# Two graph layers, mixture-of-experts feed-forward blocks and an LSTM over tokens

A Trainium2 kernel in raw Bass, and a series of changes to it. Each change is traced through the code, then its result is given.

The kernel first runs `spectrum`, where 62 reflection steps on `M`, a 128 by 64 tile, pass between the tensor engine, which fills `ps[1]` and `ps[2]`, and the vector engine, which updates `M`. Most layers then sweep over 16 groups of four token tiles held in `X`, with two buffers for most stages and the eight PSUM banks shared out anew in each layer. Every engine has its own instruction stream, and counting semaphores order them: each compute producer adds 1, each DMA adds 16, and in the loops a consumer waits for a count computed from the step or group index. Most dependent instructions on the vector engine go through `Chain`, which adds 1 to a semaphore, waits for its own count, and subtracts the total again in `reset()`.

## The kernel

This version passes the check below. Parts that the changes do not touch are left out, as marked.

~~~python
from contextlib import ExitStack
import concourse.bass as bass
from concourse import mybir
F32 = mybir.dt.float32
ALU = mybir.AluOpType
ACT = mybir.ActivationFunctionType
AX = mybir.AxisListType
ds = bass.ds
P = 128
N = 64
D = 128
B = 128
TILES = B * N // P
GT = 4
GROUPS = TILES // GT
GC = GT * P
HID = 512
C = HID // P
E = 8
EPS = 1e-5
SKIPS = 4
GATES = 4
BIAS_ROWS = SKIPS * GATES + E * C + C + 1
STEPS = N - 2
HALF = N // 2
SECT = 64
PASSES = 4
KU = 9
class Shared:
    pass
class Chain:
    def __init__(self, eng, sem):
        self.eng, self.sem, self.n = eng, sem, 0
    def __call__(self, ins):
        ins.then_inc(self.sem, 1)
        self.n += 1
        self.eng.wait_ge(self.sem, self.n)
    def reset(self):
        if self.n:
            self.eng.sem_inc(self.sem, -self.n)
        self.n = 0
def sweep(eng, step, last=GROUPS):
# ... lines 43 to 53 left out
def spectrum(nc, k, sem, A, loads, x_tok):
    with ExitStack() as own:
        def sb(name, shape):
            return own.enter_context(nc.sbuf_tensor("h_" + name, shape, F32))
        stepm, imp = sb("stepm", [P, P]), sb("imp", [P, P])
        M = sb("M", [P, N])
# ... lines 60 to 66 left out
        DD, EE, PV, RV = (sb(n, [P, N, 2]) for n in ("DD", "EE", "PV", "RV"))
        tw = sb("tw", [P, 2])
        G, oh, af, ab, zf, zb, z = (sb(n, [P, N]) for n in ("G", "oh", "af", "ab", "zf", "zb", "z"))
        YT, QT = sb("YT", [N, P]), sb("QT", [N, P])
# ... lines 71 to 81 left out
        def _(sp):
            for h in range(2):
                sp.dma_start(A[:, h * N:(h + 1) * N], loads["adj"]).then_inc(s_in, 16)
            count = 0
            for dst, src in loads["rows"](rows, rows2):
                sp.dma_start(dst, src).then_inc(s_rows, 16)
            for dst, src in loads["raw"](raw):
                sp.dma_start(dst, src).then_inc(s_raw, 16)
            for q in range(4):
                r = slice(q * TILES // 4, (q + 1) * TILES // 4)
                sp.dma_start(k.X[:, r, :], x_tok[:, r, :]).then_inc(s_load, 16)
                count += 1
            sp.wait_ge(s_zero, 2)
            for dst, src in loads["rest"]:
                sp.dma_start(dst, src).then_inc(s_load, 16)
                count += 1
            sp.wait_ge(s_load, 16 * count)
        @block.gpsimd
        def _(pool):
            pool.memset(ident[:, :], 0.0).then_inc(gch, 1)
            pool.memset(ones[:, :], 1.0).then_inc(s_const, 1)
            pool.memset(stepm[:, 0:64], 0.0).then_inc(s_const, 1)
            pool.memset(stepm[:, 64:128], 1.0).then_inc(s_const, 1)
            pool.memset(imp[:, :], 0.0).then_inc(gch, 1)
            pool.iota(iot[:, :], pattern=[[1, SECT]], base=1, channel_multiplier=0,
                      allow_small_or_imprecise_dtypes=True).then_inc(s_const, 1)
            pool.iota(c['jcol'][:, :], pattern=[[0, 1]], base=0, channel_multiplier=1,
                      allow_small_or_imprecise_dtypes=True).then_inc(s_const, 1)
            pool.wait_ge(gch, 2)
            pool.affine_select(out=ident[:, :], in_=ident[:, :], compare_op=ALU.not_equal, fill=1.0, base=0,
                               pattern=[[-1, P]], channel_multiplier=1).then_inc(gch, 1)
            pool.memset(imp[:, 64:65], 1.0).then_inc(s_const, 1)
            pool.wait_ge(gch, 3)
            pool.memset(BDU[:, :], 0.0).then_inc(s_const, 1)
            pool.memset(BDUT[:, :], 0.0).then_inc(s_const, 1)
            pool.memset(BDAT[:, :], 0.0).then_inc(s_const, 1)
            for e in range(E):
                pool.memset(k.prio[:, e:e + 1], float(E - e)).then_inc(s_const, 1)
            pool.wait_ge(s_const, 9 + E)
            pool.memset(k.b_dn0[:, :, :], 0.0).then_inc(s_zero, 1)
            pool.memset(k.b_dn1[:, :, :], 0.0).then_inc(s_zero, 1)
            pool.sem_inc(s_row, 1)
            with pool.Fori(0, STEPS // 2) as i:
                for u in range(2):
                    pool.wait_ge(s_row, i * 2 + u + 1)
                    pool.tensor_copy(ebuf[u][:, :], ident[0:N, ds(i * 2 + u, 1)].to_broadcast([N, P])).then_inc(s_eb, 1)
            pool.wait_ge(s_row, STEPS + 1)
            pool.tensor_copy(ebuf[0][:, :], ident[0:N, STEPS:STEPS + 1].to_broadcast([N, P])).then_inc(s_eb, 1)
            pool.wait_ge(s_rows, 16 * 5)
            pool.tensor_tensor(rows[0:SKIPS * GATES, :], rows[0:SKIPS * GATES, :], rows2[:, :], ALU.add).then_inc(s_sum, 1)
        @block.scalar
        def _(act):
            act.wait_ge(s_at, 1)
            act.wait_ge(s_const, 9)
            act.activation(BDAT[0:N, 0:N], ps[0][0:N, 0:N], ACT.Copy).then_inc(s_at_sb, 1)
            act.activation(BDAT[N:P, N:P], ps[0][N:P, 0:N], ACT.Copy).then_inc(s_at_sb, 1)
            act.wait_ge(s_rowsum, 1)
            act.activation(k.adjsum[:, :].rearrange("p (r t) -> p r t", t=N),
                           ps[6][0:1, None, 0:N].to_broadcast([1, GC // N, N]), ACT.Copy).then_inc(s_at_sb, 1)
            act.wait_ge(s_sq, 1)
            act.activation(T2[:, :], T1[:, :], ACT.Sqrt).then_inc(s_sqd, 1)
            with act.Fori(0, STEPS) as i:
                act.wait_ge(s_sq, i + 2)
                act.activation(c['nrm'][:, :], c['s2'][:, :], ACT.Sqrt).then_inc(s_sqd, 1)
            act.wait_ge(s_bias, 1)
            act.activation(k.bias_cols[:, :], ps[7][:, 0:BIAS_ROWS], ACT.Copy).then_inc(s_kept, 1)
            for n in range(2 * SKIPS):
                act.wait_ge(s_turn, n + 1)
                dst = (k.w_ihT, k.w_hhT)[n // SKIPS]
                w = (n % SKIPS) * GATES
                act.activation(dst[:, w:w + GATES, :].rearrange("q w d -> q (w d)"), ps[6 + n % 2][:, :],
                               ACT.Copy).then_inc(s_kept, 1)
            act.wait_ge(s_sq, STEPS + 2)
            act.activation(c['nrm'][:, :], c['nn'][:, :], ACT.Sqrt).then_inc(s_sqd, 1)
        @block.tensor
        def _(pe):
            pe.wait_ge(s_in, 32)
            pe.wait_ge(gch, 3)
            pe.wait_ge(s_const, 1)
            pe.transpose(ps[0][:, 0:N], A[:, :], ident[0:N, 0:N]).then_inc(s_at, 1)
            pe.wait_ge(s_b, 1)
            pe.matmul(ps[5][:, 0:N], ones[0:N, :], t1[0:N, :], start=True, stop=True).then_inc(s_deg, 1)
            pe.wait_ge(s_at_sb, 2)
            pe.matmul(ps[6][0:1, 0:N], ones[0:N, 0:1], BDAT[0:N, 0:N], start=True, stop=True).then_inc(s_rowsum, 1)
            with pe.Fori(0, STEPS // 2) as i:
                for u in range(2):
                    pe.wait_ge(s_eb, i * 2 + u + 1)
                    pe.wait_ge(s_M, i * 2 + u + 1)
                    pe.matmul(ps[1][:, 0:N], ebuf[u][:, :], M[0:N, :], start=True, stop=True).then_inc(s_row, 1)
                    pe.wait_ge(s_vc, i * 2 + u + 1)
                    pe.matmul(ps[2][:, 0:N], c['vc'][0:N, :].to_broadcast([N, P]), M[0:N, :],
                              start=True, stop=True).then_inc(s_p, 1)
            pe.wait_ge(s_eb, STEPS + 1)
            pe.wait_ge(s_M, STEPS + 1)
            pe.matmul(ps[1][:, 0:N], ebuf[0][:, :], M[0:N, :], start=True, stop=True).then_inc(s_row, 1)
            pe.wait_ge(s_dg, 1)
            pe.matmul(ps[2][:, 0:N], ones[0:N, :], t1[0:N, :], start=True, stop=True).then_inc(s_dgp, 1)
# ... lines 179 to 182 left out
            pe.wait_ge(s_raw, 16 * 8)
            pe.wait_ge(s_at_sb, 3)
            for n in range(2 * SKIPS):
                pe.wait_ge(s_kept, max(n, 1))
# ... lines 187 to 193 left out
            pe.matmul(ps[5][:, 0:N], QT[:, :], YT[:, 0:N], start=True, stop=True)
            pe.matmul(ps[0][:, 0:N], YT[:, :], QT[:, 0:N], start=True, stop=True).then_inc(s_u, 1)
        @block.vector
        def _(dve):
            link=Chain(dve,ch)
            def tt(o,a,b,op): return dve.tensor_tensor(o,a,b,op)
            dve.wait_ge(s_at_sb,2); dve.wait_ge(s_const,9)
            link(dve.tensor_scalar(c['t'][:,:],c['jcol'][:,:],float(N),-float(N),ALU.is_ge,ALU.mult))
            link(tt(c['jcol'][:,:],c['jcol'][:,:],c['t'][:,:],ALU.add))
            link(tt(junk[0:N,:],A[:,0:N],ps[0][0:N,0:N],ALU.add))
            link(tt(t1[0:N,:],A[:,0:N],ident[0:N,0:N],ALU.mult))
            tt(t1[0:N,:],junk[0:N,:],t1[0:N,:],ALU.subtract).then_inc(s_b,1)
            dve.wait_ge(s_deg,1)
            dve.wait_ge(s_b,1)
            link(dve.tensor_copy(DG[:,:],ps[5][:,0:N]))
            link(dve.tensor_tensor_reduce(out=vr[:,:],in0=DG[:,:],in1=ident[:,0:N],scale=1.0,scalar=0.0,op0=ALU.mult,op1=ALU.add,accum_out=c['t'][:,:]))
            dve.tensor_scalar(T1[:,:],DG[:,:],1e-30,None,ALU.max).then_inc(s_sq,1)
            dve.wait_ge(s_sq,1)
# ... lines 212 to 217 left out
            link(tt(wr[:,:],wr[:,:],T2[:,:],ALU.mult))
            link(dve.tensor_tensor_reduce(out=vr[:,:],in0=wr[:,:],in1=ident[:,0:N],scale=1.0,scalar=0.0,op0=ALU.mult,op1=ALU.add,accum_out=c['r'][:,:]))
            link(dve.tensor_scalar(wr[:,:],wr[:,:],c['r'][:,:],None,ALU.mult))
            link(dve.tensor_scalar(T1[0:N,:],ident[0:N,0:N],c['t'][0:N,:],None,ALU.mult))
            link(dve.scalar_tensor_tensor(out=T1[0:N,:],in0=junk[0:N,:],scalar=-0.5,in1=T1[0:N,:],op0=ALU.mult,op1=ALU.add))
            link(tt(M[0:N,:],T1[0:N,:],wr[0:N,:],ALU.mult))
            link(dve.memset(EB[:,:],0.0))
            link(dve.tensor_copy(M[N:P,:],ident[N:P,N:P]))
            dve.memset(c['nk'][:,:],0.0).then_inc(s_M,1)
            link.reset()
            def step(i,k):
                dve.wait_ge(s_row,i+2)
                link(tt(x[:,:],ps[1][:,0:N],stepm[:,ds(i*(-1)+63,N)],ALU.mult))
                dve.tensor_tensor_reduce(out=junk[:,:],in0=x[:,:],in1=x[:,:],scale=1.0,scalar=0.0,op0=ALU.mult,op1=ALU.add,accum_out=c['s2'][:,:]).then_inc(s_sq,1)
                link(dve.tensor_copy(c['al'][:,:],ps[1][:,ds(i+1,1)]))
                link(dve.tensor_scalar(c['sg'][:,:],c['al'][:,:],0.0,-0.5,ALU.is_ge,ALU.add))
                dve.wait_ge(s_sqd,i+2)
                link(dve.reciprocal(c['r'][:,:],c['nrm'][:,:]))
                link(dve.scalar_tensor_tensor(out=c['t'][:,:],in0=c['r'][:,:],scalar=c['s2'][:,:],in1=c['nrm'][:,:],op0=ALU.mult,op1=ALU.add))
                link(tt(c['bs'][:,:],c['t'][:,:],c['sg'][:,:],ALU.mult))
                link(dve.scalar_tensor_tensor(out=vr[:,:],in0=imp[:,ds(i*(-1)+63,N)],scalar=c['bs'][:,:],in1=x[:,:],op0=ALU.mult,op1=ALU.add))
                dve.tensor_tensor_reduce(out=junk[:,:],in0=vr[:,:],in1=ident[:,0:N],scale=1.0,scalar=0.0,op0=ALU.mult,op1=ALU.add,accum_out=c['vc'][:,:]).then_inc(s_vc,1)
                link(dve.scalar_tensor_tensor(out=c['den'][:,:],in0=c['al'][:,:],scalar=c['bs'][:,:],in1=c['s2'][:,:],op0=ALU.mult,op1=ALU.add))
                link(dve.tensor_scalar(c['den'][:,:],c['den'][:,:],1e-36,None,ALU.add))
                link(dve.reciprocal(c['tau'][:,:],c['den'][:,:]))
                link(dve.tensor_scalar(c['ht'][:,:],c['tau'][:,:],-0.5,None,ALU.mult))
                link(dve.tensor_scalar(c['ntau'][:,:],c['tau'][:,:],-1.0,None,ALU.mult))
                link(dve.tensor_copy(EB[:,ds(i,1)],c['bs'][:,:]))
                link(dve.tensor_tensor_reduce(out=junk[:,:],in0=M[:,:],in1=vr[:,:],scale=1.0,scalar=0.0,op0=ALU.mult,op1=ALU.add,accum_out=c['mc'][:,:]))
                link(dve.tensor_scalar(c['nvc'][:,:],c['vc'][:,:],-1.0,None,ALU.mult))
                dve.wait_ge(s_p,i+1)
                link(dve.tensor_tensor_reduce(out=junk[:,:],in0=ps[2][:,0:N],in1=vr[:,:],scale=1.0,scalar=0.0,op0=ALU.mult,op1=ALU.add,accum_out=c['K'][:,:]))
                link(dve.tensor_scalar(c['nk'][:,:],c['K'][:,:],c['ht'][:,:],c['tau'][:,:],ALU.mult,ALU.mult))
                link(dve.tensor_scalar(t1[:,:],vr[:,:],c['nk'][:,:],None,ALU.mult))
                link(dve.scalar_tensor_tensor(out=wr[:,:],in0=ps[2][:,0:N],scalar=c['tau'][:,:],in1=t1[:,:],op0=ALU.mult,op1=ALU.add))
                link(tt(c['t2'][:,:],c['vc'][:,:],c['nk'][:,:],ALU.mult))
                link(dve.scalar_tensor_tensor(out=c['nwc'][:,:],in0=c['mc'][:,:],scalar=c['ntau'][:,:],in1=c['t2'][:,:],op0=ALU.mult,op1=ALU.subtract))
                link(dve.scalar_tensor_tensor(out=M[:,:],in0=vr[:,:],scalar=c['nwc'][:,:],in1=M[:,:],op0=ALU.mult,op1=ALU.add))
                dve.scalar_tensor_tensor(out=M[:,:],in0=wr[:,:],scalar=c['nvc'][:,:],in1=M[:,:],op0=ALU.mult,op1=ALU.add).then_inc(s_M,1)
            with dve.Fori(0,STEPS//2) as i:
                for u in range(2):
                    step(i*2+u,u)
                link.reset()
            dve.wait_ge(s_row,STEPS+2)
            link(dve.tensor_scalar(EB[:,STEPS:STEPS+1],ps[1][:,N-1:N],-1.0,None,ALU.mult))
            tt(t1[0:N,:],M[0:N,:],ident[0:N,0:N],ALU.mult).then_inc(s_dg,1)
            link(tt(NE2[:,:],EB[:,:],EB[:,:],ALU.mult))
            link(dve.tensor_scalar(NE2[:,:],NE2[:,:],1e-30,-1.0,ALU.max,ALU.mult))
            link(dve.tensor_scalar(SB[:,:],EB[:,:],0.0,2.0,ALU.is_le,ALU.mult))
            link(dve.tensor_scalar(SB[:,:],SB[:,:],-1.0,None,ALU.add))
# ... lines 268 to 274 left out
            KU=9
# ... lines 276 to 321 left out
            dve.tensor_tensor_reduce(out=junk[:,:],in0=z[:,:],in1=z[:,:],scale=1.0,scalar=0.0,op0=ALU.mult,op1=ALU.add,accum_out=c['nn'][:,:]).then_inc(s_sq,1)
            dve.wait_ge(s_sqd,STEPS+2)
            link(dve.reciprocal(c['r'][:,:],c['nrm'][:,:]))
            link(dve.scalar_tensor_tensor(out=c['t'][:,:],in0=c['r'][:,:],scalar=c['nn'][:,:],in1=c['nrm'][:,:],op0=ALU.mult,op1=ALU.add))
# ... lines 326 to 336 left out
            THR=3e-7
# ... lines 338 to 350 left out
                if h==0: link(last)
            last.then_inc(s_yc,1)
            dve.wait_ge(s_u,1)
            link(dve.tensor_copy(BDU[0:N,0:N],ps[5][0:N,0:N])); link(dve.tensor_copy(BDU[N:P,N:P],ps[5][N:P,0:N]))
            link(dve.tensor_copy(BDUT[0:N,0:N],ps[0][0:N,0:N])); dve.tensor_copy(BDUT[N:P,N:P],ps[0][N:P,0:N]).then_inc(s_bd,1)
            dve.wait_ge(s_bd,1)
            link.reset()
def norm_stats(dve, k, link, s_std, s_std_done):
    with dve.Fori(0, GROUPS) as g:
        for j in range(GT):
            dve.bn_stats(k.st6[:, ds(g * GT + j, 1), :].rearrange("p a s -> p (a s)"),
                         k.X[:, ds(g * GT + j, 1), :].rearrange("p a d -> p (a d)")).then_inc(k.ch, 1)
        dve.wait_ge(k.ch, GT)
        dve.sem_inc(k.ch, -GT)
    me, ve, mo, vo = k.st6[:, :, 1], k.st6[:, :, 2], k.st6[:, :, 4], k.st6[:, :, 5]
    link(dve.tensor_tensor(k.va[:, :], me, mo, ALU.subtract))
# ... lines 367 to 390 left out
def group_of(buf, g):
    return buf[:, ds(g * GT, GT), :]
def cols(BIG, g):
    return BIG[:, ds(g * GC, GC)]
def layer_gnn0(nc, k, sem):
    s_std, s_std_done = sem("a_std"), sem("a_std_done")
    z_ready, mixed, mixed_sb = sem("a_z"), sem("a_mixed"), sem("a_mixed_sb")
    up_done, h_ready, dn_done, o_ready, back_done, added = (
        sem("a_up"), sem("a_h"), sem("a_dn"), sem("a_o"), sem("a_back"), sem("a_added"))
    MIX, UP, DN, BACK = [k.ps[0], k.ps[1]], [k.ps[2], k.ps[3]], [k.ps[4], k.ps[5]], [k.ps[6], k.ps[7]]
    with ExitStack() as own:
        O = [own.enter_context(nc.sbuf_tensor(f"a_O{u}", [P, GC], F32)) for u in range(2)]
        HT = [own.enter_context(nc.sbuf_tensor(f"a_H{u}", [P, GC], F32)) for u in range(2)]
        block = own.enter_context(nc.Block())
        @block.vector
        def _(dve):
            link = Chain(dve, k.ch)
            norm_stats(dve, k, link, s_std, s_std_done)
            link.reset()
            def step(g, u):
                first, end = isinstance(g, int) and g == 0, isinstance(g, int) and g == GROUPS
                if not end:
                    if not (isinstance(g, int) and g < 2):
                        dve.wait_ge(mixed, g - 1)
                    normalize(dve, k, g, u, z_ready)
                if not first:
                    v = 1 - u
                    dve.wait_ge(dn_done, g)
                    if not (isinstance(g, int) and g < 3):
                        dve.wait_ge(back_done, g - 2)
                    dve.tensor_tensor(O[v][:, :].rearrange("p (t d) -> p t d", d=D),
                                      DN[v][:, :].rearrange("p (t d) -> p t d", d=D),
                                      k.b_g0dn[:, None, :].to_broadcast([P, GT, D]), ALU.add).then_inc(o_ready, 1)
                    dve.wait_ge(back_done, g)
                    dve.tensor_tensor(group_of(k.X, g - 1), group_of(k.X, g - 1),
                                      BACK[v][:, :].rearrange("p (t d) -> p t d", d=D), ALU.add).then_inc(added, 1)
            sweep(dve, step)
            dve.wait_ge(added, GROUPS)
        @block.scalar
        def _(act):
            norm_root(act, k, s_std, s_std_done)
            def step(g, u):
                if isinstance(g, int) and g == GROUPS:
                    return
                act.wait_ge(mixed, g + 1)
                if not (isinstance(g, int) and g < 2):
                    act.wait_ge(up_done, g - 1)
                act.activation(k.ZS[u][:, :], MIX[u][:, :], ACT.Copy).then_inc(mixed_sb, 1)
                act.wait_ge(up_done, g + 1)
                if not (isinstance(g, int) and g < 2):
                    act.wait_ge(dn_done, g - 1)
                act.activation(HT[u][:, :], UP[u][:, :], ACT.Relu, bias=k.b_g0up[:, :]).then_inc(h_ready, 1)
            sweep(act, step)
        @block.tensor
        def _(pe):
            def step(g, u):
# ... lines 447 to 456 left out
                if not first:
                    pe.wait_ge(h_ready, g)
                    if not (isinstance(g, int) and g < 3):
                        pe.wait_ge(o_ready, g - 2)
                    for j in range(GT):
                        c = slice(j * P, (j + 1) * P)
# ... lines 463 to 469 left out
                if not first:
                    pe.wait_ge(o_ready, g)
                    if not (isinstance(g, int) and g < 3):
                        pe.wait_ge(added, g - 2)
# ... lines 474 to 482 left out
def gate0(nc, k, sem):
# ... lines 484 to 487 left out
    TR, GA = [k.ps[0], k.ps[1]], [k.ps[2], k.ps[3]]
    with ExitStack() as own:
        m1 = own.enter_context(nc.sbuf_tensor("b_m1", [P, TILES], F32))
        m2 = own.enter_context(nc.sbuf_tensor("b_m2", [P, TILES], F32))
        ex = own.enter_context(nc.sbuf_tensor("b_ex", [P, TILES], F32))
        k1 = own.enter_context(nc.sbuf_tensor("b_k1", [P, TILES, E], F32))
        k2 = own.enter_context(nc.sbuf_tensor("b_k2", [P, TILES, E], F32))
        tm = own.enter_context(nc.sbuf_tensor("b_tm", [P, TILES, E], F32))
        block = own.enter_context(nc.Block())
        @block.vector
        def _(dve):
# ... lines 499 to 501 left out
            def step(g, u):
                first, end = isinstance(g, int) and g == 0, isinstance(g, int) and g == GROUPS
                if not end:
                    if not (isinstance(g, int) and g < 2):
                        dve.wait_ge(turned, g - 1)
                    normalize(dve, k, g, u, z_ready)
                if not first:
                    dve.wait_ge(logits, g)
                    dve.tensor_tensor(group_of(k.LG, g - 1),
                                      GA[1 - u][:, 0:GT * E].rearrange("p (t e) -> p t e", e=E),
                                      k.b_gate0[:, None, :].to_broadcast([P, GT, E]), ALU.add).then_inc(logits_sb, 1)
# ... lines 513 to 520 left out
            link(dve.tensor_scalar(m1[:, :], ex[:, :], 1.0, None, ALU.add))
            link(dve.reciprocal(m1[:, :], m1[:, :]))
            link(dve.tensor_tensor(m2[:, :], m1[:, :], ex[:, :], ALU.mult))
            link(dve.tensor_tensor(k1[:, :, :], k1[:, :, :], m1[:, :, None].to_broadcast([P, TILES, E]), ALU.mult))
            link(dve.tensor_tensor(k2[:, :, :], k2[:, :, :], m2[:, :, None].to_broadcast([P, TILES, E]), ALU.mult))
            link(dve.tensor_tensor(k.WT[:, :, :], k1[:, :, :], k2[:, :, :], ALU.add))
            link.reset()
        @block.scalar
        def _(act):
            norm_root(act, k, s_std, s_std_done)
            def step(g, u):
                if isinstance(g, int) and g == GROUPS:
                    return
                act.wait_ge(turned, g + 1)
                if not (isinstance(g, int) and g < 2):
                    act.wait_ge(logits, g - 1)
                    act.wait_ge(kept, g - 1)
                act.activation(k.ZS[u][:, :], TR[u][:, :], ACT.Copy).then_inc(turned_sb, 1)
            sweep(act, step)
            act.wait_ge(s_ex, 1)
            act.activation(ex[:, :], m2[:, :], ACT.Exp).then_inc(s_exd, 1)
        @block.gpsimd
        def _(pool):
            def step(g, u):
                if isinstance(g, int) and g == GROUPS:
                    return
                pool.wait_ge(turned_sb, g + 1)
                pool.tensor_copy(cols(k.BIG, g), k.ZS[u][:, :]).then_inc(kept, 1)
            sweep(pool, step)
            pool.wait_ge(kept, GROUPS)
        @block.tensor
        def _(pe):
            def step(g, u):
                first, end = isinstance(g, int) and g == 0, isinstance(g, int) and g == GROUPS
                v = 1 - u
                if not end:
                    pe.wait_ge(z_ready, g + 1)
                    if not (isinstance(g, int) and g < 2):
                        pe.wait_ge(turned_sb, g - 1)
                    for j in range(GT):
                        c = slice(j * P, (j + 1) * P)
                        last = pe.transpose(TR[u][:, c], k.ZB[u][:, c], k.ident[:, :])
                    last.then_inc(turned, 1)
                if not first:
                    pe.wait_ge(turned_sb, g)
                    if not (isinstance(g, int) and g < 3):
                        pe.wait_ge(logits_sb, g - 2)
                    for j in range(GT):
                        last = pe.matmul(GA[v][:, j * E:(j + 1) * E], k.ZS[v][:, j * P:(j + 1) * P],
                                         k.w_gate0[:, :], start=True, stop=True)
                    last.then_inc(logits, 1)
            sweep(pe, step)
def experts0(nc, k, sem):
    up, gelu, dn, comb = sem("c_up"), sem("c_gelu"), sem("c_dn"), sem("c_comb")
    w_st, w_tr, w_trs, b_done = sem("c_wst"), sem("c_wtr"), sem("c_wtrs"), sem("c_bdone")
    UP, Y, TRW, BI = k.ps[0:4], k.ps[4:6], k.ps[6], k.ps[7]
    with ExitStack() as own:
        H = [own.enter_context(nc.sbuf_tensor(f"c_H{u}", [P, C, GC], F32)) for u in range(2)]
        ws = own.enter_context(nc.sbuf_tensor("c_ws", [P, GT * E], F32))
        wsT = own.enter_context(nc.sbuf_tensor("c_wsT", [GT * E, P], F32))
        block = own.enter_context(nc.Block())
        @block.tensor
        def _(pe):
# ... lines 584 to 589 left out
            def fall(n, e):
                b = e % 2
                pe.wait_ge(gelu, n * C + 2 * C)
                pe.wait_ge(comb, n + 1)
                for j in range(GT):
                    for c in range(C):
# ... lines 596 to 598 left out
            def bias(g):
                pe.wait_ge(w_st, g + 1)
                pe.transpose(TRW[0:GT * E, 0:P], ws[:, :], k.ident[:, :]).then_inc(w_tr, 1)
                pe.wait_ge(w_trs, g + 1)
                pe.matmul(BI[:, :], wsT[:, :], k.b_dn0[:, :, :].rearrange("q t d -> q (t d)"),
# ... lines 604 to 618 left out
        def _(act):
            act.sem_inc(gelu, C)
            def group(g):
                for e in range(E):
                    for c in range(C):
                        n = (g * E + e) * C + c
                        act.wait_ge(up, n + 1)
                        if c == 0:
                            act.wait_ge(dn, g * E + e + 1)
                        act.activation(H[e % 2][:, c, :], UP[c][:, :], ACT.Gelu,
                                       bias=k.b_up0[:, e * C + c:e * C + c + 1]).then_inc(gelu, 1)
                    if e == 1:
                        act.wait_ge(w_tr, g + 2)
                        act.activation(wsT[:, :], TRW[0:GT * E, 0:P], ACT.Copy).then_inc(w_trs, 1)
            with act.Fori(0, GROUPS) as g:
                group(g)
        @block.vector
        def _(dve):
            dve.sem_inc(comb, 2)
            dve.sem_inc(w_tr, 1)
            link = Chain(dve, k.ch)
            with dve.Fori(0, GROUPS) as g:
                dve.wait_ge(w_tr, g + 1)
                dve.tensor_copy(ws[:, :].rearrange("p (t e) -> p t e", e=E), group_of(k.WT, g)).then_inc(w_st, 1)
                dve.wait_ge(b_done, g + 1)
                link(dve.tensor_tensor(group_of(k.X, g), group_of(k.X, g),
                                       BI[:, :].rearrange("p (t d) -> p t d", d=D), ALU.add))
                for e in range(E):
                    dve.wait_ge(dn, g * E + e + 3)
                    for j in range(GT):
                        xt = k.X[:, ds(g * GT + j, 1), :].rearrange("p a d -> p (a d)")
                        last = dve.scalar_tensor_tensor(
                            out=xt, in0=Y[e % 2][:, j * D:(j + 1) * D],
                            scalar=k.WT[:, ds(g * GT + j, 1), e:e + 1].rearrange("p a e -> p (a e)"),
                            in1=xt, op0=ALU.mult, op1=ALU.add)
                        if j < GT - 1:
                            last.then_inc(k.ch, 1)
                    link.n += GT - 1
                    last.then_inc(comb, 1)
                    if e < E - 1:
                        dve.wait_ge(comb, g * E + e + 3)
                    dve.wait_ge(k.ch, link.n)
                link.reset()
            dve.wait_ge(comb, GROUPS * E + 2)
def gnn1(nc, k, sem):
    s_std, s_std_done = sem("d_std"), sem("d_std_done")
    z_ready, mixed, mixed_sb, up, h_ready, dn, o_ready, mix2, h2 = (
        sem("d_z"), sem("d_mixed"), sem("d_mixed_sb"), sem("d_up"), sem("d_h"), sem("d_dn"), sem("d_o"),
        sem("d_mix2"), sem("d_h2"))
    MIX, UP, DN, MIX2 = k.ps[0:2], k.ps[2:4], k.ps[4:6], k.ps[6:8]
    with ExitStack() as own:
        O = [own.enter_context(nc.sbuf_tensor(f"d_O{u}", [P, GC], F32)) for u in range(2)]
        HT = [own.enter_context(nc.sbuf_tensor(f"d_H{u}", [P, GC], F32)) for u in range(2)]
        block = own.enter_context(nc.Block())
        @block.vector
        def _(dve):
            link = Chain(dve, k.ch)
            norm_stats(dve, k, link, s_std, s_std_done)
            link.reset()
            def step(g, u):
                first, end = isinstance(g, int) and g == 0, isinstance(g, int) and g == GROUPS
                if not end:
                    if not (isinstance(g, int) and g < 2):
                        dve.wait_ge(mixed, g - 1)
                    normalize(dve, k, g, u, z_ready)
                if not first:
                    v = 1 - u
                    dve.wait_ge(dn, g)
                    if not (isinstance(g, int) and g < 3):
                        dve.wait_ge(mix2, g - 2)
                    dve.tensor_tensor(O[v][:, :].rearrange("p (t d) -> p t d", d=D),
                                      DN[v][:, :].rearrange("p (t d) -> p t d", d=D),
                                      k.b_g1b[:, None, :].to_broadcast([P, GT, D]), ALU.add).then_inc(o_ready, 1)
            sweep(dve, step)
        @block.scalar
        def _(act):
            norm_root(act, k, s_std, s_std_done)
            def step(g, u):
                first, end = isinstance(g, int) and g == 0, isinstance(g, int) and g == GROUPS
                if not end:
                    act.wait_ge(mixed, g + 1)
                    if not (isinstance(g, int) and g < 2):
                        act.wait_ge(up, g - 1)
                    act.activation(k.ZS[u][:, :], MIX[u][:, :], ACT.Copy).then_inc(mixed_sb, 1)
                    act.wait_ge(up, g + 1)
                    if not (isinstance(g, int) and g < 2):
                        act.wait_ge(dn, g - 1)
                    act.activation(HT[u][:, :], UP[u][:, :], ACT.Relu).then_inc(h_ready, 1)
                if not first:
                    act.wait_ge(mix2, g)
                    act.activation(cols(k.BIG, g - 1), MIX2[1 - u][:, :], ACT.Relu).then_inc(h2, 1)
            sweep(act, step)
            act.wait_ge(h2, GROUPS)
        @block.tensor
        def _(pe):
            def step(g, u):
# ... lines 715 to 724 left out
                if not first:
                    pe.wait_ge(h_ready, g)
                    if not (isinstance(g, int) and g < 3):
                        pe.wait_ge(o_ready, g - 2)
                    for j in range(GT):
                        c = slice(j * P, (j + 1) * P)
                        last = pe.matmul(DN[v][:, c], HT[v][:, c], k.w_g1[:, 1, :], start=True, stop=True)
                    last.then_inc(dn, 1)
                if not end:
# ... lines 734 to 736 left out
                    pe.matmul(UP[u][:, :], k.w_g1[:, 0, :], k.ZS[u][:, :], start=True, stop=False)
                    pe.matmul(UP[u][:, :], k.b_g1a[:, :], k.adjsum[:, :], start=False, stop=True).then_inc(up, 1)
                if not first:
                    pe.wait_ge(o_ready, g)
                    if not (isinstance(g, int) and g < 3):
                        pe.wait_ge(h2, g - 2)
# ... lines 743 to 751 left out
def lstm(nc, k, sem):
    fed, gated, cell, tanh_c, hid = sem("e_fed"), sem("e_gated"), sem("e_cell"), sem("e_tanhc"), sem("e_hid")
    hv = k.BIG[:, :].rearrange("h (b t) -> h b t", t=N)
    with ExitStack() as own:
        def own_sb(name):
            return [own.enter_context(nc.sbuf_tensor(f"e_{name}{u}", [P, GC], F32)) for u in range(2)]
# ... lines 758 to 795 left out
        def _(act):
            act.sem_inc(gated, 2)
            for p, nw, rows, pairs, base in plan():
                with act.Fori(0, pairs) as i:
                    for s in range(p):
                        for u in range(2):
                            n = i * (2 * p) + (base + 2 * s + u)
                            act.wait_ge(fed, n + 1)
                            act.wait_ge(hid, n + 1)
                            for j in ([0, 2, 3] if s == 0 else [0, 1, 2, 3]):
                                w = (p - 1) * GATES + j
                                last = act.activation(gates[j][u][:, 0:rows * nw], k.ps[4 * u + j][:, 0:rows * nw],
                                                      ACT.Tanh if j == 2 else ACT.Sigmoid,
                                                      bias=k.b_lstm[:, w:w + 1])
                            last.then_inc(gated, 1)
                        for u in range(2):
                            n = i * (2 * p) + (base + 2 * s + u)
                            act.wait_ge(cell, n + 1)
                            act.activation(tcs[u][:, 0:rows * nw], cs[u][:, 0:rows * nw], ACT.Tanh).then_inc(tanh_c, 1)
# ... lines 815 to 842 left out
def add_back(nc, k, sem):
    copied, turned, added = sem("f_copied"), sem("f_turned"), sem("f_added")
    with nc.Block() as block:
        @block.scalar
        def _(act):
            def step(g, u):
                if isinstance(g, int) and g == GROUPS:
                    return
                if not (isinstance(g, int) and g < 2):
                    act.wait_ge(turned, g - 1)
                act.activation(k.ZS[u][:, :], cols(k.BIG, g), ACT.Copy).then_inc(copied, 1)
            sweep(act, step)
        @block.tensor
        def _(pe):
            def step(g, u):
                if isinstance(g, int) and g == GROUPS:
                    return
                pe.wait_ge(copied, g + 1)
                if not (isinstance(g, int) and g < 2):
                    pe.wait_ge(added, g - 1)
                for j in range(GT):
                    c = slice(j * P, (j + 1) * P)
                    last = pe.transpose(k.ps[u][:, c], k.ZS[u][:, c], k.ident[:, :])
                last.then_inc(turned, 1)
            sweep(pe, step)
        @block.vector
        def _(dve):
            def step(g, u):
                if isinstance(g, int) and g == GROUPS:
                    return
                dve.wait_ge(turned, g + 1)
                dve.tensor_tensor(group_of(k.X, g), group_of(k.X, g),
                                  k.ps[u][:, :].rearrange("p (t d) -> p t d", d=D), ALU.add).then_inc(added, 1)
            sweep(dve, step)
            dve.wait_ge(added, GROUPS)
def experts1(nc, k, sem, out_tok):
# ... lines 879 to 882 left out
    UP, Y, TR, GA = k.ps[0:2], k.ps[2:6], k.ps[6], k.ps[7]
    with ExitStack() as own:
        def mine(name, shape):
            return own.enter_context(nc.sbuf_tensor("g_" + name, shape, F32))
        H = [mine(f"H{u}", [P, C, GC]) for u in range(2)]
# ... lines 888 to 893 left out
        def _(sp):
            with sp.Fori(0, GROUPS) as g:
                sp.wait_ge(fin, g + 1)
                sp.dma_start(out_tok[:, ds(g * GT, GT), :], group_of(k.X, g)).then_inc(stored, 16)
            sp.wait_ge(stored, 16 * GROUPS)
        @block.tensor
        def _(pe):
            def half(g, v, tiles):
                for j in tiles:
                    b = 2 * (j % 2)
                    if not (isinstance(g, int) and g == 0 and j < 2):
                        pe.wait_ge(comb, g * GT + (j - 1))
                    for h in range(2):
                        for c in range(C):
# ... lines 908 to 911 left out
            def step(g, u):
                first, end = isinstance(g, int) and g == 0, isinstance(g, int) and g == GROUPS
                v = 1 - u
                if not end:
                    pe.wait_ge(z_ready, g + 1)
                    if not first:
                        pe.wait_ge(b_done, g - 1) if not (isinstance(g, int) and g == 1) else None
                        if not (isinstance(g, int) and g == 1):
                            pe.wait_ge(fin, g - 1)
# ... lines 921 to 932 left out
                if not first:
                    pe.wait_ge(w_ready, g)
                    pe.transpose(GA[0:GT * E, P:2 * P], w2[v][:, :, :].rearrange("p t e -> p (t e)"),
                                 k.ident[:, :]).then_inc(w_tr, 1)
                    half(g - 1, v, (2, 3))
                    pe.wait_ge(w_trs, g)
# ... lines 939 to 949 left out
        def _(act):
            norm_root(act, k, s_std, s_std_done)
            def step(g, u):
                first, end = isinstance(g, int) and g == 0, isinstance(g, int) and g == GROUPS
                if not end:
                    act.wait_ge(turned, g + 1)
                    if not (isinstance(g, int) and g < 2):
                        act.wait_ge(up, (g - 1) * C)
                    act.activation(k.ZS[u][:, :], TR[:, :], ACT.Copy).then_inc(turned_sb, 1)
                    for c in range(C):
                        act.wait_ge(up, g * C + (c + 1))
                        if c == 0 and not (isinstance(g, int) and g < 2):
                            act.wait_ge(dn, (g - 1) * GT)
                        act.activation(H[u][:, c, :], UP[c % 2][:, :], ACT.Gelu,
                                       bias=k.b_up1[:, c:c + 1]).then_inc(gelu, 1)
                if not first:
                    act.wait_ge(w_tr, g)
                    act.activation(wsT[:, :], GA[0:GT * E, P:2 * P], ACT.Copy).then_inc(w_trs, 1)
                if not end:
                    act.wait_ge(s_lm, g + 1)
                    act.activation(lx[:, :, :], lx[:, :, :], ACT.Exp).then_inc(s_ex, 1)
            sweep(act, step)
        @block.vector
        def _(dve):
            link = Chain(dve, k.ch)
            norm_stats(dve, k, link, s_std, s_std_done)
            link.reset()
            def step(g, u):
                first, end = isinstance(g, int) and g == 0, isinstance(g, int) and g == GROUPS
                v = 1 - u
                if not end:
                    if not (isinstance(g, int) and g < 2):
                        dve.wait_ge(turned, g - 1)
                    normalize(dve, k, g, u, z_ready)
                if not first:
                    dve.wait_ge(w_ready, g)
                    for j in range(GT):
                        dve.wait_ge(dn, (g - 1) * GT + (j + 1))
                        b = 2 * (j % 2)
                        xt = k.X[:, ds((g - 1) * GT + j, 1), :].rearrange("p a d -> p (a d)")
                        for e in range(E):
                            ins = dve.scalar_tensor_tensor(out=xt, in0=Y[b + e // 4][:, (e % 4) * D:(e % 4 + 1) * D],
                                                           scalar=w2[v][:, j, e:e + 1], in1=xt,
                                                           op0=ALU.mult, op1=ALU.add)
                            if e < E - 1:
                                link(ins)
                        ins.then_inc(comb, 1)
                        dve.wait_ge(comb, (g - 1) * GT + (j + 1))
                    dve.wait_ge(b_done, g)
                    dve.tensor_tensor(group_of(k.X, g - 1), group_of(k.X, g - 1),
                                      TR[:, :].rearrange("p (t d) -> p t d", d=D), ALU.add).then_inc(fin, 1)
                if not end:
# ... lines 1002 to 1006 left out
                                      ALU.subtract).then_inc(s_lm, 1)
                    dve.wait_ge(s_ex, g + 1)
                    link(dve.tensor_reduce(out=tot[:, :], in_=lx[:, :, :], axis=AX.X, op=ALU.add))
                    link(dve.reciprocal(tot[:, :], tot[:, :]))
                    dve.tensor_tensor(w2[u][:, :, :], wt[:, :, :], tot[:, :, None].to_broadcast([P, GT, E]),
                                      ALU.mult).then_inc(w_ready, 1)
                link.reset()
            sweep(dve, step)
def gnn_ffn_kernel(nc, x, adj, g0_W1, g0_b1, g0_W2, g0_b2, f0_Wg, f0_bg, f0_W1, f0_b1, f0_W2, f0_b2,
                   g1_W0, g1_b0, g1_W1, g1_b1, Wih, Whh, bih, bhh, f1_W1, f1_b1, f1_Wg, f1_bg, f1_Wd, f1_bd, out):
    x_tok = x.rearrange("b n d -> (b n) d").rearrange("(t p) d -> p t d", p=P)
    out_tok = out.rearrange("b n d -> (b n) d").rearrange("(t p) d -> p t d", p=P)
    with ExitStack() as ctx:
        def sb(name, shape, stack=ctx):
            return stack.enter_context(nc.sbuf_tensor(name, shape, F32))
        def sem(name):
            return ctx.enter_context(nc.semaphore(name))
        ps = [ctx.enter_context(nc.psum_tensor(f"ps{i}", [P, GC], F32)) for i in range(8)]
        X = sb("X", [P, TILES, D])
        BIG = sb("BIG", [P, B * N])
        k = Shared()
        k.ps, k.X, k.BIG = ps, X, BIG
        k.w_g0 = sb("w_g0", [P, 2, D])
        k.w_g1 = sb("w_g1", [P, 2, D])
        k.w_gate0 = sb("w_gate0", [P, E])
        k.w_up0 = sb("w_up0", [P, E, HID])
        k.w_dn0 = sb("w_dn0", [P, E, C, D])
        k.w_up1 = sb("w_up1", [P, HID])
# ... lines 1035 to 1063 left out
        A = sb("A", [N, P])
# ... lines 1065 to 1096 left out
_INS = ['x', 'adj', 'L0_gnn_W1', 'L0_gnn_b1', 'L0_gnn_W2', 'L0_gnn_b2', 'L0_ffn_Wg', 'L0_ffn_bg', 'L0_ffn_W1',
# ... lines 1098 to 1100 left out
_OUTS = [((128, 64, 128), 'float32')]
def kernel(**inputs):
# ... lines 1103 to 1108 left out
    for name in _INS:
        a = _np.ascontiguousarray(inputs[name])
        arrays[f"in_{name}_dram"] = a
        args.append(nc.dram_tensor(f"in_{name}_dram", a.shape, _mybir.dt.from_np(a.dtype), kind="ExternalInput").ap())
    for i, (shape, dtype) in enumerate(_OUTS):
        dt = _mybir.dt.from_np(_np.dtype(dtype))
        args.append(nc.dram_tensor(f"out_{i}_dram", shape, dt, kind="ExternalOutput").ap())
# ... lines 1116 to 1119 left out
~~~

## The check

Each version is built for the chip and then run in the instruction-level simulator with its race detector on. The run must end, and the outputs must be finite and agree with the reference within bounds. A version can fail by a data race (a PSUM bank conflict among them), a semaphore race, a deadlock, NaN or inf, wrong values, a read of memory that it has not written, or a refusal by the build. The simulator fills memory that was never written with NaN and refuses most reads of bytes that still belong to an earlier tile.

## Change 1, to the kernel above

~~~diff
--- before.py
+++ after.py
@@ -258,7 +258,7 @@
                 for u in range(2):
                     step(i*2+u,u)
                 link.reset()
-            dve.wait_ge(s_row,STEPS+2)
+            dve.wait_ge(s_row,STEPS+1)
             link(dve.tensor_scalar(EB[:,STEPS:STEPS+1],ps[1][:,N-1:N],-1.0,None,ALU.mult))
             tt(t1[0:N,:],M[0:N,:],ident[0:N,0:N],ALU.mult).then_inc(s_dg,1)
             link(tt(NE2[:,:],EB[:,:],EB[:,:],ALU.mult))
~~~

The change lowers the vector engine's wait after the reflection loop from `s_row` at `STEPS+2` to `s_row` at `STEPS+1`. Two things are to be checked: whether the last matmul into `ps[1]` has completed before `EB[:,STEPS:STEPS+1]` is taken from it, and whether the loop's final write of `M` is complete and visible before `t1` takes its diagonal.

`pool.sem_inc(s_row, 1)` puts `s_row` at 1, and each matmul into `ps[1]` adds 1. The tensor engine's loop runs `STEPS` = 62 of them, which brings the count to 63; the closing matmul with `ebuf[0]` brings it to 64. The new wait asks for 63. The last loop step already waited for that number through `dve.wait_ge(s_row,i+2)` at `i` = 61, so the new wait holds nothing back.

The closing matmul waits for `s_eb` and for `s_M` at 63, which the last write of `M` raises. Neither counts the read of `ps[1][:,N-1:N]` into `EB`, which the vector engine issues right after that write. One engine reads bank `ps[1]` on all 128 partitions while the other writes it, and no semaphore orders the two.

The diagonal does not break. `t1` is issued after `link` has waited for the `EB` instruction, which stands behind the write of `M` in the strictly FIFO vector queue. The unordered use of `ps[1]` is what fails.

Verdict: it fails with a data race.

Result: the version failed with a data race.

~~~text
PsumBankConflict: PSUM bank conflict (core 0): PE WRITE(ps1) and the earlier DVE READ(ps1) both use PSUM bank 1, partitions 0-31, and nothing orders them: the earlier instruction is DVE instruction #1823 and engine PE is only synchronized with DVE instructions through #1822. Two engines may not access one 2048-byte PSUM bank within the same 32-partition quadrant at the same time, reads included and whether or not their bytes overlap (here partitions 0-127 on DVE and 0-127 on PE): the bank is one single-ported RAM per partition and the hardware does not arbitrate. On trn2 the NEFF runs to completion and NRT reports TRAINIUM_NC_ERROR_TYPE_PSUM_COLLISION (NRT_EXEC_COMPLETED_WITH_ERR, code 1004), a colliding read can return corrupted data and a colliding Activation or DVE write is mostly dropped; measured for every pairing of a PE write, an Activation read or write and a DVE read or write in one block, clean across quadrants and across banks. Order the two with a semaphore wait, or put them on different banks. (neuron-cc's scheduler fences such pairs, in a pass concourse does not run; Tile serializes the accesses to each PSUM bank.)
[cut]
~~~

## Change 2, to the kernel above

~~~diff
--- before.py
+++ after.py
@@ -1,4 +1,5 @@
 from contextlib import ExitStack
+from types import SimpleNamespace
 import concourse.bass as bass
 from concourse import mybir
 F32 = mybir.dt.float32
@@ -26,8 +27,6 @@
 SECT = 64
 PASSES = 4
 KU = 9
-class Shared:
-    pass
 class Chain:
     def __init__(self, eng, sem):
         self.eng, self.sem, self.n = eng, sem, 0
@@ -120,12 +119,11 @@
             pool.wait_ge(s_const, 9 + E)
             pool.memset(k.b_dn0[:, :, :], 0.0).then_inc(s_zero, 1)
             pool.memset(k.b_dn1[:, :, :], 0.0).then_inc(s_zero, 1)
-            pool.sem_inc(s_row, 1)
             with pool.Fori(0, STEPS // 2) as i:
                 for u in range(2):
-                    pool.wait_ge(s_row, i * 2 + u + 1)
+                    pool.wait_ge(s_row, i * 2 + u)
                     pool.tensor_copy(ebuf[u][:, :], ident[0:N, ds(i * 2 + u, 1)].to_broadcast([N, P])).then_inc(s_eb, 1)
-            pool.wait_ge(s_row, STEPS + 1)
+            pool.wait_ge(s_row, STEPS)
             pool.tensor_copy(ebuf[0][:, :], ident[0:N, STEPS:STEPS + 1].to_broadcast([N, P])).then_inc(s_eb, 1)
             pool.wait_ge(s_rows, 16 * 5)
             pool.tensor_tensor(rows[0:SKIPS * GATES, :], rows[0:SKIPS * GATES, :], rows2[:, :], ALU.add).then_inc(s_sum, 1)
@@ -226,7 +224,7 @@
             dve.memset(c['nk'][:,:],0.0).then_inc(s_M,1)
             link.reset()
             def step(i,k):
-                dve.wait_ge(s_row,i+2)
+                dve.wait_ge(s_row,i+1)
                 link(tt(x[:,:],ps[1][:,0:N],stepm[:,ds(i*(-1)+63,N)],ALU.mult))
                 dve.tensor_tensor_reduce(out=junk[:,:],in0=x[:,:],in1=x[:,:],scale=1.0,scalar=0.0,op0=ALU.mult,op1=ALU.add,accum_out=c['s2'][:,:]).then_inc(s_sq,1)
                 link(dve.tensor_copy(c['al'][:,:],ps[1][:,ds(i+1,1)]))
@@ -243,6 +241,7 @@
                 link(dve.tensor_scalar(c['ht'][:,:],c['tau'][:,:],-0.5,None,ALU.mult))
                 link(dve.tensor_scalar(c['ntau'][:,:],c['tau'][:,:],-1.0,None,ALU.mult))
                 link(dve.tensor_copy(EB[:,ds(i,1)],c['bs'][:,:]))
+                link(dve.tensor_scalar(c['nvc'][:,:],c['vc'][:,:],-1.0,None,ALU.mult)) if False else None
                 link(dve.tensor_tensor_reduce(out=junk[:,:],in0=M[:,:],in1=vr[:,:],scale=1.0,scalar=0.0,op0=ALU.mult,op1=ALU.add,accum_out=c['mc'][:,:]))
                 link(dve.tensor_scalar(c['nvc'][:,:],c['vc'][:,:],-1.0,None,ALU.mult))
                 dve.wait_ge(s_p,i+1)
@@ -258,7 +257,7 @@
                 for u in range(2):
                     step(i*2+u,u)
                 link.reset()
-            dve.wait_ge(s_row,STEPS+2)
+            dve.wait_ge(s_row,STEPS+1)
             link(dve.tensor_scalar(EB[:,STEPS:STEPS+1],ps[1][:,N-1:N],-1.0,None,ALU.mult))
             tt(t1[0:N,:],M[0:N,:],ident[0:N,0:N],ALU.mult).then_inc(s_dg,1)
             link(tt(NE2[:,:],EB[:,:],EB[:,:],ALU.mult))
@@ -628,17 +627,16 @@
                         act.activation(H[e % 2][:, c, :], UP[c][:, :], ACT.Gelu,
                                        bias=k.b_up0[:, e * C + c:e * C + c + 1]).then_inc(gelu, 1)
                     if e == 1:
-                        act.wait_ge(w_tr, g + 2)
+                        act.wait_ge(w_tr, g + 1)
                         act.activation(wsT[:, :], TRW[0:GT * E, 0:P], ACT.Copy).then_inc(w_trs, 1)
             with act.Fori(0, GROUPS) as g:
                 group(g)
         @block.vector
         def _(dve):
             dve.sem_inc(comb, 2)
-            dve.sem_inc(w_tr, 1)
             link = Chain(dve, k.ch)
             with dve.Fori(0, GROUPS) as g:
-                dve.wait_ge(w_tr, g + 1)
+                dve.wait_ge(w_tr, g)
                 dve.tensor_copy(ws[:, :].rearrange("p (t e) -> p t e", e=E), group_of(k.WT, g)).then_inc(w_st, 1)
                 dve.wait_ge(b_done, g + 1)
                 link(dve.tensor_tensor(group_of(k.X, g), group_of(k.X, g),
@@ -655,11 +653,9 @@
                             last.then_inc(k.ch, 1)
                     link.n += GT - 1
                     last.then_inc(comb, 1)
-                    if e < E - 1:
-                        dve.wait_ge(comb, g * E + e + 3)
                     dve.wait_ge(k.ch, link.n)
+                    dve.wait_ge(comb, g * E + e + 3)
                 link.reset()
-            dve.wait_ge(comb, GROUPS * E + 2)
 def gnn1(nc, k, sem):
     s_std, s_std_done = sem("d_std"), sem("d_std_done")
     z_ready, mixed, mixed_sb, up, h_ready, dn, o_ready, mix2, h2 = (
@@ -1024,8 +1020,7 @@
         ps = [ctx.enter_context(nc.psum_tensor(f"ps{i}", [P, GC], F32)) for i in range(8)]
         X = sb("X", [P, TILES, D])
         BIG = sb("BIG", [P, B * N])
-        k = Shared()
-        k.ps, k.X, k.BIG = ps, X, BIG
+        k = SimpleNamespace(ps=ps, X=X, BIG=BIG)
         k.w_g0 = sb("w_g0", [P, 2, D])
         k.w_g1 = sb("w_g1", [P, 2, D])
         k.w_gate0 = sb("w_gate0", [P, E])
~~~

The change drops the initial increments of `s_row` and `w_tr`, lowers their printed waits by one, waits on `comb` after every expert, and replaces `Shared` with `SimpleNamespace`. Two things are to be checked: whether every `s_row` wait still names the matmul that fills `ps[1]` or frees `ebuf`, and whether the `w_tr` waits still order `ws`, `TRW` and `wsT` in `experts0`.

Without the seed, matmul `n` into `ps[1]`, counted from 0, leaves `s_row` at `n + 1`. `dve.wait_ge(s_row,i+1)` therefore names the matmul of its own step. The pool engine waits for `n` before it fills `ebuf[n % 2]`, so matmul `n - 2`, the buffer's last reader, is done. At the end the pool waits for 62 and the vector engine for 63, the closing matmul.

The transpose of group `g` now leaves `w_tr` at `g + 1`. The scalar engine waits for that before it reads `TRW`, and the vector engine waits for `g` before it rewrites `ws`. In `bias`, the wait on `w_trs` keeps the next transpose off `TRW`. That transpose also stands behind the previous `BI` matmul, and matmuls complete in program order (the Trainium skill, TensorE page), so `wsT` is free.

`comb` keeps its seed of 2, so expert `e` leaves `g * E + e + 3`, exactly the count waited for. `SimpleNamespace` holds the same buffers, and the `if False` line emits nothing.

Verdict: it passes the check.

Result: the version passed the check.

## Change 3, on top of change 2

This one passes the check and is taken as given; some later changes start from it.

~~~diff
--- before.py
+++ after.py
@@ -225,7 +225,7 @@
             link.reset()
             def step(i,k):
                 dve.wait_ge(s_row,i+1)
-                link(tt(x[:,:],ps[1][:,0:N],stepm[:,ds(i*(-1)+63,N)],ALU.mult))
+                link(tt(x[:,:],ps[1][:,0:N],stepm[:,ds(63-i,N)],ALU.mult))
                 dve.tensor_tensor_reduce(out=junk[:,:],in0=x[:,:],in1=x[:,:],scale=1.0,scalar=0.0,op0=ALU.mult,op1=ALU.add,accum_out=c['s2'][:,:]).then_inc(s_sq,1)
                 link(dve.tensor_copy(c['al'][:,:],ps[1][:,ds(i+1,1)]))
                 link(dve.tensor_scalar(c['sg'][:,:],c['al'][:,:],0.0,-0.5,ALU.is_ge,ALU.add))
@@ -233,7 +233,7 @@
                 link(dve.reciprocal(c['r'][:,:],c['nrm'][:,:]))
                 link(dve.scalar_tensor_tensor(out=c['t'][:,:],in0=c['r'][:,:],scalar=c['s2'][:,:],in1=c['nrm'][:,:],op0=ALU.mult,op1=ALU.add))
                 link(tt(c['bs'][:,:],c['t'][:,:],c['sg'][:,:],ALU.mult))
-                link(dve.scalar_tensor_tensor(out=vr[:,:],in0=imp[:,ds(i*(-1)+63,N)],scalar=c['bs'][:,:],in1=x[:,:],op0=ALU.mult,op1=ALU.add))
+                link(dve.scalar_tensor_tensor(out=vr[:,:],in0=imp[:,ds(63-i,N)],scalar=c['bs'][:,:],in1=x[:,:],op0=ALU.mult,op1=ALU.add))
                 dve.tensor_tensor_reduce(out=junk[:,:],in0=vr[:,:],in1=ident[:,0:N],scale=1.0,scalar=0.0,op0=ALU.mult,op1=ALU.add,accum_out=c['vc'][:,:]).then_inc(s_vc,1)
                 link(dve.scalar_tensor_tensor(out=c['den'][:,:],in0=c['al'][:,:],scalar=c['bs'][:,:],in1=c['s2'][:,:],op0=ALU.mult,op1=ALU.add))
                 link(dve.tensor_scalar(c['den'][:,:],c['den'][:,:],1e-36,None,ALU.add))
@@ -653,9 +653,11 @@
                             last.then_inc(k.ch, 1)
                     link.n += GT - 1
                     last.then_inc(comb, 1)
+                    if e < E - 1:
+                        dve.wait_ge(comb, g * E + e + 3)
                     dve.wait_ge(k.ch, link.n)
-                    dve.wait_ge(comb, g * E + e + 3)
                 link.reset()
+            dve.wait_ge(comb, GROUPS * E + 2)
 def gnn1(nc, k, sem):
     s_std, s_std_done = sem("d_std"), sem("d_std_done")
     z_ready, mixed, mixed_sb, up, h_ready, dn, o_ready, mix2, h2 = (
~~~

## Change 4, on top of change 3

~~~diff
--- before.py
+++ after.py
@@ -225,7 +225,7 @@
             link.reset()
             def step(i,k):
                 dve.wait_ge(s_row,i+1)
-                link(tt(x[:,:],ps[1][:,0:N],stepm[:,ds(63-i,N)],ALU.mult))
+                link(tt(x[:,:],ps[1][:,0:N],stepm[:,ds(i*(-1)+63,N)],ALU.mult))
                 dve.tensor_tensor_reduce(out=junk[:,:],in0=x[:,:],in1=x[:,:],scale=1.0,scalar=0.0,op0=ALU.mult,op1=ALU.add,accum_out=c['s2'][:,:]).then_inc(s_sq,1)
                 link(dve.tensor_copy(c['al'][:,:],ps[1][:,ds(i+1,1)]))
                 link(dve.tensor_scalar(c['sg'][:,:],c['al'][:,:],0.0,-0.5,ALU.is_ge,ALU.add))
@@ -233,7 +233,7 @@
                 link(dve.reciprocal(c['r'][:,:],c['nrm'][:,:]))
                 link(dve.scalar_tensor_tensor(out=c['t'][:,:],in0=c['r'][:,:],scalar=c['s2'][:,:],in1=c['nrm'][:,:],op0=ALU.mult,op1=ALU.add))
                 link(tt(c['bs'][:,:],c['t'][:,:],c['sg'][:,:],ALU.mult))
-                link(dve.scalar_tensor_tensor(out=vr[:,:],in0=imp[:,ds(63-i,N)],scalar=c['bs'][:,:],in1=x[:,:],op0=ALU.mult,op1=ALU.add))
+                link(dve.scalar_tensor_tensor(out=vr[:,:],in0=imp[:,ds(i*(-1)+63,N)],scalar=c['bs'][:,:],in1=x[:,:],op0=ALU.mult,op1=ALU.add))
                 dve.tensor_tensor_reduce(out=junk[:,:],in0=vr[:,:],in1=ident[:,0:N],scale=1.0,scalar=0.0,op0=ALU.mult,op1=ALU.add,accum_out=c['vc'][:,:]).then_inc(s_vc,1)
                 link(dve.scalar_tensor_tensor(out=c['den'][:,:],in0=c['al'][:,:],scalar=c['bs'][:,:],in1=c['s2'][:,:],op0=ALU.mult,op1=ALU.add))
                 link(dve.tensor_scalar(c['den'][:,:],c['den'][:,:],1e-36,None,ALU.add))
@@ -980,7 +980,6 @@
                         dve.wait_ge(turned, g - 1)
                     normalize(dve, k, g, u, z_ready)
                 if not first:
-                    dve.wait_ge(w_ready, g)
                     for j in range(GT):
                         dve.wait_ge(dn, (g - 1) * GT + (j + 1))
                         b = 2 * (j % 2)
@@ -1008,6 +1007,7 @@
                     link(dve.reciprocal(tot[:, :], tot[:, :]))
                     dve.tensor_tensor(w2[u][:, :, :], wt[:, :, :], tot[:, :, None].to_broadcast([P, GT, E]),
                                       ALU.mult).then_inc(w_ready, 1)
+                    dve.wait_ge(w_ready, g + 1)
                 link.reset()
             sweep(dve, step)
 def gnn_ffn_kernel(nc, x, adj, g0_W1, g0_b1, g0_W2, g0_b2, f0_Wg, f0_bg, f0_W1, f0_b1, f0_W2, f0_b2,
~~~

The change restores the `i*(-1)+63` offsets and, in `experts1`, moves the vector engine's `w_ready` wait from before the combine to just after the write of `w2[u]`. Two things are to be checked: whether `w2[v]` is complete before every `scalar_tensor_tensor` that reads it, and whether `w_ready` reaches `g + 1` at the new wait without work that comes after it.

In `experts1` one `tensor_tensor` per step writes `w2[u]` and adds 1 to `w_ready`, so the write of group `g` brings it to `g + 1`. The vector engine's readers are the `scalar_tensor_tensor` calls of the following step, which take `w2[v]` with `v = 1 - u`. In the version it starts from, the wait in front of them asked for that step's `g`. The new line asks for the same count right behind the write, and the next step's combine, the one at `g == GROUPS` included, is issued after it. Step 0 combines nothing.

The new wait depends only on the instruction ahead of it. That instruction reads `wt` and `tot`, `tot` has been waited for by `link(dve.reciprocal(...))`, and `s_ex` at `g + 1` was passed before both. Nothing behind the wait is needed to reach `g + 1`, so no circle forms. The tensor engine keeps its own `pe.wait_ge(w_ready, g)`.

The offsets `i*(-1)+63` run from 63 to 2, as `63-i` does, and select the same columns.

Verdict: it passes the check.

Result: the version passed the check.

## Change 5, on top of change 3

~~~diff
--- before.py
+++ after.py
@@ -225,7 +225,7 @@
             link.reset()
             def step(i,k):
                 dve.wait_ge(s_row,i+1)
-                link(tt(x[:,:],ps[1][:,0:N],stepm[:,ds(63-i,N)],ALU.mult))
+                link(tt(x[:,:],ps[1][:,0:N],stepm[:,ds(i*(-1)+63,N)],ALU.mult))
                 dve.tensor_tensor_reduce(out=junk[:,:],in0=x[:,:],in1=x[:,:],scale=1.0,scalar=0.0,op0=ALU.mult,op1=ALU.add,accum_out=c['s2'][:,:]).then_inc(s_sq,1)
                 link(dve.tensor_copy(c['al'][:,:],ps[1][:,ds(i+1,1)]))
                 link(dve.tensor_scalar(c['sg'][:,:],c['al'][:,:],0.0,-0.5,ALU.is_ge,ALU.add))
@@ -233,7 +233,7 @@
                 link(dve.reciprocal(c['r'][:,:],c['nrm'][:,:]))
                 link(dve.scalar_tensor_tensor(out=c['t'][:,:],in0=c['r'][:,:],scalar=c['s2'][:,:],in1=c['nrm'][:,:],op0=ALU.mult,op1=ALU.add))
                 link(tt(c['bs'][:,:],c['t'][:,:],c['sg'][:,:],ALU.mult))
-                link(dve.scalar_tensor_tensor(out=vr[:,:],in0=imp[:,ds(63-i,N)],scalar=c['bs'][:,:],in1=x[:,:],op0=ALU.mult,op1=ALU.add))
+                link(dve.scalar_tensor_tensor(out=vr[:,:],in0=imp[:,ds(i*(-1)+63,N)],scalar=c['bs'][:,:],in1=x[:,:],op0=ALU.mult,op1=ALU.add))
                 dve.tensor_tensor_reduce(out=junk[:,:],in0=vr[:,:],in1=ident[:,0:N],scale=1.0,scalar=0.0,op0=ALU.mult,op1=ALU.add,accum_out=c['vc'][:,:]).then_inc(s_vc,1)
                 link(dve.scalar_tensor_tensor(out=c['den'][:,:],in0=c['al'][:,:],scalar=c['bs'][:,:],in1=c['s2'][:,:],op0=ALU.mult,op1=ALU.add))
                 link(dve.tensor_scalar(c['den'][:,:],c['den'][:,:],1e-36,None,ALU.add))
@@ -406,6 +406,7 @@
             link = Chain(dve, k.ch)
             norm_stats(dve, k, link, s_std, s_std_done)
             link.reset()
+            dve.sem_inc(o_ready, 0) if False else None
             def step(g, u):
                 first, end = isinstance(g, int) and g == 0, isinstance(g, int) and g == GROUPS
                 if not end:
@@ -523,7 +524,6 @@
             link(dve.tensor_tensor(k1[:, :, :], k1[:, :, :], m1[:, :, None].to_broadcast([P, TILES, E]), ALU.mult))
             link(dve.tensor_tensor(k2[:, :, :], k2[:, :, :], m2[:, :, None].to_broadcast([P, TILES, E]), ALU.mult))
             link(dve.tensor_tensor(k.WT[:, :, :], k1[:, :, :], k2[:, :, :], ALU.add))
-            link.reset()
         @block.scalar
         def _(act):
             norm_root(act, k, s_std, s_std_done)
~~~

The change restores the `i*(-1)+63` offsets, adds an expression guarded by `if False` in `layer_gnn0`, and removes the closing `link.reset()` in `gate0`. Two things are to be checked: whether `k.ch` is at the value that the new `Chain` in `experts0` assumes when it starts from zero, and whether the rewritten `ds` offsets select the same columns of `stepm` and `imp`.

The six `link` calls that end `gate0` each add 1 to the chain semaphore, and only `link.reset()` subtracted them. Without it `k.ch` enters `experts0` at 6 or more, while `link = Chain(dve, k.ch)` starts there from `n = 0`. In group 0 the first chained instruction adds `BI` into `group_of(k.X, g)`, and its wait asks for `k.ch` at 1. That number is already there, so the wait passes with the add still running.

The next instruction is the `scalar_tensor_tensor` of expert 0, which reads `xt`, a tile of the same group, as `in1`. Before it stands only the wait on `dn`. `fall` waits for `gelu` and `comb`, neither of which counts the add. The Trainium skill's VectorE page says that a same-engine read after a write needs a semaphore, so this read of `k.X` is unordered. `link.reset()` removes only each group's own 25 counts, so the surplus remains.

The offsets are sound: `i*(-1)+63` runs from 63 to 2, as `63-i` does. The `if False` line emits nothing.

Verdict: it fails with a data race.

Result: the version failed with a data race.

~~~text
RaceCondition: Single-core race (core 0)
READ(X) without proper synchronization with prior op WRITE(X) which is DVE instruction #3274, but this READ is only synchronized with DVE instructions through #3273.
Prior Instruction I-3468 : DVE TensorTensor out=[dt.float32@X_set:R[DVE_tmp_3473][[8192, 128], [1, 512]]] in=[dt.float32@X_set:R[DVE_tmp_3473][[8192, 128], [1, 512]], dt.float32@ps7_set:[[512, 128], [1, 512]]] op=AluOpType.add  update:S[ch]++1
[cut]
~~~

## Change 6, to the kernel above

~~~diff
--- before.py
+++ after.py
@@ -628,7 +628,7 @@
                         act.activation(H[e % 2][:, c, :], UP[c][:, :], ACT.Gelu,
                                        bias=k.b_up0[:, e * C + c:e * C + c + 1]).then_inc(gelu, 1)
                     if e == 1:
-                        act.wait_ge(w_tr, g + 2)
+                        act.wait_ge(w_tr, g + 1)
                         act.activation(wsT[:, :], TRW[0:GT * E, 0:P], ACT.Copy).then_inc(w_trs, 1)
             with act.Fori(0, GROUPS) as g:
                 group(g)
~~~

The change lowers the scalar engine's wait before the `wsT` copy in `experts0` from `w_tr` at `g + 2` to `w_tr` at `g + 1`. Two things are to be checked: whether the transpose of the current group into `TRW` has completed before that copy reads it, and whether the previous group's matmul into `BI` has finished with `wsT` before it is overwritten.

`dve.sem_inc(w_tr, 1)` seeds `w_tr`, so the transpose of group `g` brings it to `g + 2`. The lowered wait asks for `g + 1`: in group 0 that is 1, which the seed alone supplies.

The scalar engine's waits on `up` do not help. In `bias` the tensor engine issues the transpose and then at once waits for `w_trs`, which this very copy raises, and the copy stands behind the eight `Gelu` calls of experts 0 and 1. The tensor engine therefore has to issue the matmuls for those calls before it enters `bias(g)`, and the transpose comes after everything the scalar engine has waited for. The transpose itself waits only for `w_st`. The read of `TRW[0:GT * E, 0:P]` and the write of it meet in bank `ps[6]`, partitions 0 to 31, with no order, and `wsT` takes what the bank held before.

In group 0 no earlier matmul into `BI` reads `wsT`, so the second place is untouched when the bank already fails.

Verdict: it fails with a data race.

Result: the version failed with a data race.

~~~text
PsumBankConflict: PSUM bank conflict (core 0): PE WRITE(ps6) and the earlier Activation READ(ps6) both use PSUM bank 6, partitions 0-31, and nothing orders them: the earlier instruction is Activation instruction #136 and engine PE is only synchronized with Activation instructions through #135. Two engines may not access one 2048-byte PSUM bank within the same 32-partition quadrant at the same time, reads included and whether or not their bytes overlap (here partitions 0-31 on Activation and 0-31 on PE): the bank is one single-ported RAM per partition and the hardware does not arbitrate. On trn2 the NEFF runs to completion and NRT reports TRAINIUM_NC_ERROR_TYPE_PSUM_COLLISION (NRT_EXEC_COMPLETED_WITH_ERR, code 1004), a colliding read can return corrupted data and a colliding Activation or DVE write is mostly dropped; measured for every pairing of a PE write, an Activation read or write and a DVE read or write in one block, clean across quadrants and across banks. Order the two with a semaphore wait, or put them on different banks. (neuron-cc's scheduler fences such pairs, in a pass concourse does not run; Tile serializes the accesses to each PSUM bank.)
[cut]
~~~

## Change 7, on top of change 2

~~~diff
--- before.py
+++ after.py
@@ -653,9 +653,11 @@
                             last.then_inc(k.ch, 1)
                     link.n += GT - 1
                     last.then_inc(comb, 1)
+                    if e < E - 1:
+                        dve.wait_ge(comb, g * E + e + 3)
                     dve.wait_ge(k.ch, link.n)
-                    dve.wait_ge(comb, g * E + e + 3)
                 link.reset()
+            dve.wait_ge(comb, GROUPS * E + 2)
 def gnn1(nc, k, sem):
     s_std, s_std_done = sem("d_std"), sem("d_std_done")
     z_ready, mixed, mixed_sb, up, h_ready, dn, o_ready, mix2, h2 = (
~~~

The change makes the vector engine in `experts0` wait on `comb` before `k.ch`, skips that `comb` wait for each group's last expert, and adds one after the loop. Two things are to be checked: whether each expert's update of `k.X` is complete before the next expert reads the same tile, and whether a group's last update is complete before anything that depends on it.

In each group `link` counts 1 for the `BI` add, and every expert adds 3 for its updates of `j` = 0 to 2, so `link.n` ends at 25. The update of `j` = 3 goes to `comb`, which starts at 2 and stands at `g * E + e + 3` after expert `e`. For `e` from 0 to 6 the vector engine passes both waits before the next expert reads the same four tiles. Their order does not matter, since both counts come from instructions already issued.

After `e` = 7 the wait on `k.ch` at 25 remains, and `link.reset()` removes exactly those 25. Only the update of tile 3 is still open. The next group's add names four other tiles of `k.X`, and its expert 0 waits for `(g + 1) * E + 3`, one above the open update's count. The bank in `Y` that this update reads is reused two experts on, and `fall` waits there for `comb` at `n + 1`, which includes it. After group 15 the wait for `GROUPS * E + 2` = 130 covers the seed and all 128 experts.

Verdict: it passes the check.

Result: the version passed the check.

## Change 8, to the kernel above

~~~diff
--- before.py
+++ after.py
@@ -226,7 +226,7 @@
             dve.memset(c['nk'][:,:],0.0).then_inc(s_M,1)
             link.reset()
             def step(i,k):
-                dve.wait_ge(s_row,i+2)
+                dve.wait_ge(s_row,i+1)
                 link(tt(x[:,:],ps[1][:,0:N],stepm[:,ds(i*(-1)+63,N)],ALU.mult))
                 dve.tensor_tensor_reduce(out=junk[:,:],in0=x[:,:],in1=x[:,:],scale=1.0,scalar=0.0,op0=ALU.mult,op1=ALU.add,accum_out=c['s2'][:,:]).then_inc(s_sq,1)
                 link(dve.tensor_copy(c['al'][:,:],ps[1][:,ds(i+1,1)]))
~~~

The change lowers the vector engine's wait at the head of each reflection step in `spectrum` from `s_row` at `i+2` to `s_row` at `i+1`. Two things are to be checked: whether the current step's matmul into `ps[1]` has completed before `x` and `c['al']` are read from it, and whether the previous step's write of `M` is ordered before this step's reads of `M`.

The pool engine executes `pool.sem_inc(s_row, 1)` before it fills any `ebuf`, so `s_row` is 1 with no matmul done, and the matmul of step `i` brings it to `i + 2`. The lowered wait asks for `i + 1`, the count of the step before. At `i` = 0 the seed alone meets it.

The first matmul into `ps[1]` waits for `s_M` at 1, raised by `dve.memset(c['nk'][:,:],0.0)`. From that `memset` the vector engine goes straight on to `ps[1][:,0:N]` for `x`, while the matmul has only then been released. The printed matmuls ahead of it write `ps[0]`, `ps[5]` and `ps[6]`, so the 64 columns read here have never been written. In later steps the same wait admits the previous row, and `c['al']` is taken from it too.

The reads of `M` hold. The last write of `M` in step `i - 1` is followed in the FIFO vector queue by several chained instructions, each waited for, before `c['mc']` reads `M`. The read of the unwritten `ps[1]` is what fails.

Verdict: it reads memory that it has not written, or goes out of bounds.

Result: the version read memory that it had not written, or went out of bounds.

~~~text
RuntimeError: Attempt to read data for psum tensor ps1 (id: 2) accessed memory that's uninitialized
~~~
